# A change to a kernel

A Trainium2 kernel in raw Bass. Each change is traced through the code before it is run; then its result is given, and at the end why.

## The inputs

From the reference program:

~~~python
kernel_name = 'mk_conv_attn_hybrid_d2_conv_nchw512_r4_aa1917'
~~~

The reference program's inputs, by name, type and shape:

~~~text
x: float32 [4, 128, 16, 16]
L0_conv_wf: float32 [32, 128]
L0_conv_bf: float32 [32]
L0_conv_gf: float32 [32]
L0_conv_betaf: float32 [32]
L0_conv_mf: float32 [32]
L0_conv_vf: float32 [32]
L0_conv_wg: float32 [32, 128]
L0_conv_bg: float32 [32]
L0_conv_gg: float32 [32]
L0_conv_betag: float32 [32]
L0_conv_mg: float32 [32]
L0_conv_vg: float32 [32]
L0_conv_wh: float32 [32, 128]
L0_conv_bh: float32 [32]
L0_conv_wv: float32 [128, 32]
L0_conv_bv: float32 [128]
L1_attn_Wk: float32 [128, 128]
L1_attn_bk: float32 [128]
L1_attn_Wq: float32 [128, 128]
L1_attn_bq: float32 [128]
L1_attn_Wv: float32 [128, 128]
L1_attn_bv: float32 [128]
L1_ffn_Wg: float32 [128, 8]
L1_ffn_W1: float32 [8, 128, 512]
L1_ffn_W2: float32 [8, 512, 128]
~~~

## The kernel

This version passes the check below. Parts that the changes do not touch are left out, as marked.

~~~python
import concourse.bass as bass
from concourse import mybir
from contextlib import ExitStack
def conv_attention_moe_kernel(
    nc: bass.Bass,
    x: bass.AP,
    wf: bass.AP, bf: bass.AP, gf: bass.AP, betaf: bass.AP, mf: bass.AP, vf: bass.AP,
    wg: bass.AP, bg: bass.AP, gg: bass.AP, betag: bass.AP, mg: bass.AP, vg: bass.AP,
    wh: bass.AP, bh: bass.AP, wv: bass.AP, bv: bass.AP,
    Wk: bass.AP, bk: bass.AP, Wq: bass.AP, bq: bass.AP, Wv: bass.AP, bvalue: bass.AP,
    Wgate: bass.AP, W1: bass.AP, W2: bass.AP,
    out: bass.AP,
):
    fp32 = mybir.dt.float32
    fp16 = mybir.dt.float16
# ... lines 16 to 21 left out
    B, C, H, W = x.shape
    N = H * W
    P = 128
    A = N // P
    T = B * A
    MID = wf.shape[0]
    E, _, F = W1.shape
    FC = F // P
    NH = 2
# ... lines 31 to 37 stand in the diff
    TOPS = 8
    BN_EPS = 1e-5
    LN_EPS = 1e-5
    NEG = -1e30
    XS = 16.0
    WS = 256.0
# ... lines 44 to 54 stand in the diff
    GS = 256.0
# ... lines 56 to 61 stand in the diff
    def half(h):
# ... lines 63 to 88 stand in the diff
        branches_high:3 rec0:0 attention_low:0 max0:2 max0:3 rec0:1 add0:0 stats0:0 aggr0:0
        add0:1 stats0:1 rec0:2 aggr0:1 norm0:0 rec0:3 value_bias_low:0 norm0:1 normT_copy:0
# ... lines 91 to 105 stand in the diff
            step, k = word.split(":")
            yield step, int(k)
    ctx = ExitStack()
    with ctx:
        def sb(name, shape, dt=fp32):
            return ctx.enter_context(nc.sbuf_tensor(name, shape, dt))
        def sb_in(place, name, shape, dt=fp32):
            return place.enter_context(nc.sbuf_tensor(name, shape, dt))
        def sem(name):
            return ctx.enter_context(nc.semaphore(name))
# ... lines 116 to 137 left out
        ident = sb("ident", [P, P])
# ... lines 139 to 177 left out
        rec1 = sb("rec1", [P, T])
        prob1 = sb("prob1", [P, B, LW])
        t1 = sb("t1", [P, T, P])
        st1 = sb("st1", [P, T, 6])
        mv1 = sb("mv1", [P, T, 2])
# ... lines 183 to 189 stand in the diff
        gap = sb("gap", [P, T, 1])
        tanh = sb("tanh", [P, T, 1])
        g = sb("g", [P, 2, T])
        gw = sb("gw", [P, 2, T, E])
        gate = sb("gate", [P, T, E])
        oh = sb("oh", [P, 2, T, E])
        chosen = sb("chosen", [P, ST, E], fp16)
        whole = sb("whole", [P, E])
        before = sb("before", [P, E + 1, E])
        fill = sb("fill", [P, E + 1, E])
        first = sb("first", [P, E + 1])
# ... lines 201 to 223 left out
        slot_gate = sb("slot_gate", [P, NB])
        row_half = rows[:, :, 0:LEAD + P].bitcast(fp16)
        row_z = row_half[:, :, META:META + 2 * P]
        row_meta = rows[:, :, LEAD + P:LEAD + ROW]
        picked = sb("picked", [P, GB, 2])
        W1f = sb("W1f", [P, E, F])
# ... lines 230 to 235 stand in the diff
            xl = sb_in(attention, "xl", [P, B, N], fp16)
            fg = sb_in(attention, "fg", [MK, 2, 2, N])
# ... lines 238 to 240 left out
        with ExitStack() as experts:
            xg = sb_in(experts, "xg", [P, NB - GB, ROW])
            pick = sb_in(experts, "pick", [P, PR, SN], fp16)
            xz = sb_in(experts, "xz", [P, 2, 2 * P], fp16)
# ... lines 245 to 250 stand in the diff
        slot_z = xg[:, :, 0:P].bitcast(fp16)
        slot_meta = xg[:, :, P:ROW]
        bank = [ctx.enter_context(nc.psum_tensor(f"bank{i}", [P, 512], fp32)) for i in range(8)]
        pS = pPT = pU = pYT = pKQ = pL = pR = pZ = bank[0:4]
        pV = [bank[4], bank[5], bank[4], bank[5]]
# ... lines 256 to 273 stand in the diff
        bn_in = sem("bn_in")
# ... lines 275 to 279 left out
        w_in = [sem(f"w_in{e}") for e in range(E)]
# ... lines 281 to 350 left out
        zT_done = sem("zT_done")
# ... lines 352 to 360 left out
        zT_ready = sem("zT_ready")
        rows_high_ready = sem("rows_high_ready")
        rows_low_ready = sem("rows_low_ready")
# ... lines 364 to 368 left out
        chosen_ready = sem("chosen_ready")
# ... lines 370 to 373 left out
        gate_row_ready = sem("gate_row_ready")
# ... lines 375 to 380 stand in the diff
        row_ready = sem("row_ready")
        slot_at_ready = sem("slot_at_ready")
        meta_ready = sem("meta_ready")
# ... lines 384 to 391 left out
        outl_ready = sem("outl_ready")
        sum_done = sem("sum_done")
        total_ready = sem("total_ready")
        total_dve = sem("total_dve")
        dense_ready = sem("dense_ready")
        w1h_ready = sem("w1h_ready")
        w1l_ready = sem("w1l_ready")
        ws_ready = sem("ws_ready")
        wl_pool = sem("wl_pool")
        up_done = sem("up_done")
        hid_ready = sem("hid_ready")
        down_done = sem("down_done")
# ... lines 404 to 413 stand in the diff
            return picked[:, n, 0:1] if n < GB else slot_meta[:, n - GB, 0:1]
        def w1_low(e):
            return (wl_pool, e + 1) if e < POOL_WEIGHTS else (w1l_ready, e - POOL_WEIGHTS + 1)
# ... lines 417 to 421 left out
        def _(sync):
# ... lines 423 to 436 left out
            for e in range(E):
                sync.dma_start(W1f[:, e, :], W1[e, :, :]).then_inc(w_in[e], 16)
                sync.dma_start(W2f[:, e, :].rearrange("p (c d) -> p c d", c=FC),
                               W2[e, :, :].rearrange("(c p) d -> p c d", p=P)).then_inc(w_in[e], 16)
            sync.wait_ge(zero_row_set, 1)
            sync.dma_start(rows_dram.rearrange("(n p) c -> p n c", p=P)[:, GB:NB, :],
                           zero_row[:, :].unsqueeze(1).broadcast_to([P, NB - GB, ROW])).then_inc(zeros_out, 16)
            sync.wait_ge(scattered, 16 * 2 * ST)
            for q in range(len(LOADS)):
                r = slice(sum(LOADS[:q]), sum(LOADS[:q + 1]))
# ... lines 447 to 460 stand in the diff
            pool.memset(ident[:, :], 0.0).then_inc(zero_set, 1)
# ... lines 462 to 521 left out
            def rstd(b, mv, ve, rs, mv_ready, ve_ready, rs_ready):
                r = slice(A * b, A * b + A)
                pool.wait_ge(mv_ready, b + 1)
                pool.tensor_scalar(ve[:, r], mv[:, r, 1], LN_EPS, None, ALU.add).then_inc(ve_ready, 1)
# ... lines 526 to 529 left out
            def residual(b):
                r = slice(A * b, A * b + A)
                pool.wait_ge(y_ready, b + 1)
# ... lines 533 to 545 stand in the diff
                pool.wait_ge(zeros_out, 16)
# ... lines 547 to 551 left out
            def branches_low(b):
                pool.wait_ge(fgh_ready, b + 1)
                for w, r in ((0, 2), (1, 1)):
                    q = slice(r * MID, (r + 1) * MID)
                    last = pool.tensor_tensor(fg3[q, b, w, :], fg[q, b % 2, w, :], fg3[q, b, w, :],
                                              ALU.subtract)
                last.then_inc(fg3_ready, 1)
# ... lines 559 to 566 stand in the diff
                pool.tensor_tensor(W1l[:, e, :], W1f[:, e, :], W1h[:, e, :], ALU.subtract).then_inc(wl_pool, 1)
            steps = {"weights_scale": weights_scale, "first_weights_low": first_weights_low,
                     "branches_low": branches_low, "bn_pow": bn_pow, "rstd0": rstd_0,
                     "residual": residual, "rstd1": rstd_1, "slot_constants": slot_constants, "first_constants": first_constants, "scatter": scatter,
# ... lines 571 to 576 stand in the diff
            def tokens_high(h):
                act.wait_ge(x_in[h], 16)
                act.activation(xh[:, half(h), :], xT[:, half(h), :], ACT.Copy).then_inc(xh_ready, 1)
            def attention_high(_):
                act.wait_ge(attnw_in, ATTNW_IN)
                act.activation(awh[:, :], aw[:, :], ACT.Copy, scale=WS).then_inc(awh_ready, 1)
            def value_bias_high(_):
                act.wait_ge(bias_row_in, 32)
                act.activation(value_bias[:, :], bvalue_rows[:, :], ACT.Copy,
                               scale=WS).then_inc(value_bias_h_ready, 1)
# ... lines 587 to 591 left out
            def branch_copy(h):
                r = slice(h * HT, (h + 1) * HT)
                act.wait_ge(hv_done, h + 1)
                act.activation(hv[:, r, :].rearrange("p t n -> p (t n)"), pHV[h][:, :], ACT.Copy,
                               scale=1.0 / WS).then_inc(hv_ready, 1)
# ... lines 597 to 615 left out
            def norm_high(b):
                act.wait_ge(yT_done, b + 1)
                act.activation(yTh[:, b, :], pYT[b][:, 0:N], ACT.Copy, scale=XS).then_inc(yTh_ready, 1)
            def keys_copy(b):
                act.wait_ge(kq_done, b + 1)
                act.activation(kT[:, b, :], pKQ[b][:, 0:N], ACT.Identity,
                               scale=1.0 / (XS * WS), bias=bias_cols[:, 0:1]).then_inc(kq_ready, 1)
                act.activation(qT[:, b, :], pKQ[b][:, N:2 * N], ACT.Identity,
                               scale=1.0 / (XS * WS), bias=bias_cols[:, 1:2]).then_inc(kq_ready, 1)
            def exp_1(b):
                act.wait_ge(nmax1_ready, A * (b + 1))
                for a in range(A):
                    i = A * b + a
# ... lines 629 to 634 stand in the diff
            def rows_high(b):
                r = sorted_tiles(b)
                act.wait_ge(z_ready, b + 1)
                act.activation(row_z[:, r, 0:P], z[:, DT + r.start:DT + r.stop, :],
                               ACT.Copy).then_inc(rows_high_ready, 1)
            def tanhs(_):
# ... lines 641 to 655 stand in the diff
                act.activation(outh[:, n % YR, :], pDN[n % 2][:, 0:P], ACT.Copy,
                               scale=slot_gate[:, n:n + 1]).then_inc(outh_ready, 1)
            def total_copy():
                act.wait_ge(sum_done, NB)
                act.activation(total[:, 2 * N:3 * N], bank[3][:, 0:N], ACT.Copy).then_inc(total_ready, 1)
                act.activation(total[:, 3 * N:4 * N], bank[3][:, N:2 * N], ACT.Copy).then_inc(total_ready, 1)
            def weights(e):
                if e < POOL_WEIGHTS:
                    act.wait_ge(ws_ready, e + 1)
                else:
# ... lines 666 to 678 stand in the diff
                    act.wait_ge(turn_done, n - 1)
                act.activation(xz[:, n % 2, :], pGET[:, META:META + 2 * P], ACT.Copy).then_inc(xz_ready, 1)
            steps = {"tokens_high": tokens_high, "branch_copy": branch_copy, "tokens_copy": tokens_copy,
# ... lines 682 to 688 stand in the diff
                block(n)
            for n in range(NB - 2, NB):
# ... lines 691 to 693 left out
        def _(dve):
# ... lines 695 to 814 left out
            def scale_values(b):
# ... lines 816 to 835 left out
            def top_two(k):
                r = ROUTED[k]
                dve.wait_ge(rt_done, k + 1)
                for i in range(r.start, r.stop):
                    dve.max(top[:, i, :], pRT[k][:, (i - r.start) * E:(i - r.start + 1) * E]).then_inc(top_ready, 1)
                dve.wait_ge(top_ready, r.stop)
# ... lines 842 to 848 stand in the diff
                index = topi[:, :, 0:2].rearrange("p t k -> p k t").unsqueeze(3).broadcast_to([P, 2, T, E])
                lane = iota_e[:, :].unsqueeze(1).unsqueeze(1).broadcast_to([P, 2, T, E])
                dve.wait_ge(iota_set, 1)
                dve.tensor_tensor(oh[:, :, :, :], index, lane, ALU.is_equal).then_inc(oh_ready, 1)
                dve.wait_ge(oh_ready, 1)
                dve.tensor_tensor(chosen[:, :, :], oh[:, 0, DT:T, :], oh[:, 1, DT:T, :],
                                  ALU.add).then_inc(chosen_ready, 1)
            def gates(_):
                dve.wait_ge(tanh_ready, 1)
                dve.tensor_scalar(g[:, 0, :], tanh[:, :, 0], -0.5, 0.5, ALU.mult, ALU.add).then_inc(g_ready, 1)
                dve.tensor_scalar(g[:, 1, :], tanh[:, :, 0], 0.5, 0.5, ALU.mult, ALU.add).then_inc(g_ready, 1)
                dve.tensor_scalar(row_meta[:, :, 1], tanh[:, DT:T, 0], -0.5, 0.5, ALU.mult,
                                  ALU.add).then_inc(meta_ready, 1)
                dve.tensor_copy(row_meta[:, :, 2], tanh[:, DT:T, 0]).then_inc(meta_ready, 1)
            def gate_rows(_):
                dve.wait_ge(g_ready, 2)
                dve.tensor_tensor(gw[:, :, :, :], oh[:, :, :, :], g[:, :, :].unsqueeze(3).broadcast_to([P, 2, T, E]),
                                  ALU.mult).then_inc(gw_ready, 1)
                dve.wait_ge(gw_ready, 1)
                dve.tensor_tensor(gate[:, :, :], gw[:, 0, :, :], gw[:, 1, :, :], ALU.add).then_inc(gate_ready, 1)
                dve.wait_ge(gate_ready, 1)
                dve.wait_ge(token_set, 2)
                dve.tensor_scalar(row_half[:, :, 1:1 + E], gate[:, DT:T, :], GS, None,
                                  ALU.mult).then_inc(gate_row_ready, 1)
                dve.wait_ge(gate_row_ready, 1)
                dve.scalar_tensor_tensor(out=row_half[:, :, 2 + E:2 + 2 * E], in0=gate[:, DT:T, :], scalar=GS,
                                         in1=row_half[:, :, 1:1 + E], op0=ALU.mult,
# ... lines 876 to 887 stand in the diff
                if n >= PR:
# ... lines 889 to 893 left out
            def gathered(n):
# ... lines 895 to 897 left out
                dve.tensor_reduce(picked[:, n, :], parts[:, 0:2 + n:1 + n, :], AX.X, ALU.add).then_inc(picked_ready, 1)
# ... lines 899 to 901 left out
            def first_slots(_):
# ... lines 903 to 916 left out
            def slots(_):
# ... lines 918 to 932 left out
            def blocks(_):
# ... lines 934 to 938 left out
                with nc.allow_low_precision(reason="counts of at most E - 1"):
                    dve.tensor_reduce(block_row[:, :], passed[:, :, :], AX.X, ALU.add).then_inc(row_ready, 1)
            def slot_gates(_):
# ... lines 942 to 946 left out
                dve.tensor_tensor(more[:, :], second[:, :], slot_meta[:, :, 2], ALU.mult).then_inc(slot_step, 1)
                dve.wait_ge(slot_step, 11)
                dve.tensor_tensor(slot_gate[:, GB:NB], more[:, :], slot_meta[:, :, 1],
                                  ALU.add).then_inc(slot_gate_ready, 1)
# ... lines 951 to 960 stand in the diff
                    dve.wait_ge(sum_done, n - GR + 1)
# ... lines 962 to 973 stand in the diff
                if n + 1 < GB:
                    turn_copy(n + 1)
# ... lines 976 to 979 left out
                if n + 2 == GB + 1:
                    dense_copy(n + 2)
                spread_tokens(n)
# ... lines 983 to 1009 stand in the diff
                     "fold_prepare": fold_prepare, "fold_copy": fold_copy,
                     "max0": max_0, "rec0": rec_0, "add0": add_0,
                     "stats0": stats_0, "aggr0": aggr_0, "norm0": norm_0, "normT_copy": normT_copy,
                     "max1": max_1, "rec1": rec_1,
                     "scale_values": scale_values, "add1": add_1, "stats1": stats_1, "aggr1": aggr_1,
# ... lines 1015 to 1021 stand in the diff
                block(n)
            for n in range(NB - 2, NB):
# ... lines 1024 to 1026 left out
        def _(pe):
# ... lines 1028 to 1139 left out
            def logits(b):
# ... lines 1141 to 1150 left out
            def read(b):
# ... lines 1152 to 1157 left out
            def finalT(b):
# ... lines 1159 to 1162 left out
                last.then_inc(zT_done, 1)
            def route(k):
                pe.wait_ge(attnw_in, ATTNW_IN)
                pe.wait_ge(vals_ready, B)
                r = ROUTED[k]
                pe.wait_ge(zT_ready, r.stop // A)
# ... lines 1169 to 1171 left out
                last.then_inc(rt_done, 1)
# ... lines 1173 to 1179 stand in the diff
                    last = pe.matmul(o[:, i + 1:ST + 1, :], all_ones[:, :],
                                     chosen[:, i:i + 1, :].broadcast_to([P, ST - i, E]),
                                     start=False, stop=(i == ST - 1), skip_group_check=True)
                last.then_inc(places_done, 1)
# ... lines 1184 to 1189 stand in the diff
            expert = {n: n for n in range(E)}
            def experts_of(q):
                pe.wait_ge(row_ready, 1)
                _, values = nc.values_load_multi_w_load_instructions(
# ... lines 1194 to 1197 left out
            def turn(n):
# ... lines 1199 to 1206 left out
                else:
                    pe.wait_ge(xg_in[load_of(n)], 16)
                    if n == GB:
                        pe.wait_ge(xz_ready, GB)
                        pe.wait_ge(picked_ready, GB)
                    else:
                        pe.wait_ge(zg_ready, n - 1)
                    rows_of = slot_z[:, n - GB, :]
# ... lines 1215 to 1243 stand in the diff
                    pe.wait_ge(rows_high_ready, B)
                    pe.wait_ge(rows_low_ready, B)
                    pe.wait_ge(gate_row_ready, 2)
                    pe.wait_ge(topi_ready, T - A)
                else:
                    pe.wait_ge(xz_ready, n)
# ... lines 1250 to 1255 left out
            def up_block(n):
                e = expert[n]
# ... lines 1258 to 1264 stand in the diff
                    pe.matmul(o, W1h[:, e, ch], zg[:, n % XR, 0:P], start=True, stop=False)
                    pe.matmul(o, W1h[:, e, ch], zg[:, n % XR, P:2 * P], start=False, stop=False)
                    last = pe.matmul(o, W1l[:, e, ch], zg[:, n % XR, 0:P], start=False, stop=True)
# ... lines 1268 to 1278 stand in the diff
                pe.wait_ge(spread_ready, n + 1)
# ... lines 1280 to 1284 left out
            def block(n):
# ... lines 1286 to 1291 stand in the diff
                    turn(n + 2)
# ... lines 1293 to 1298 left out
            steps = {"convsT": convsT, "convs": convs, "bnT": bnT, "foldT": foldT, "fold": fold_convs,
# ... lines 1300 to 1306 stand in the diff
            for n in range(NB):
# ... lines 1308 to 1337 left out
~~~

## The check

Each version is built for the chip and then run in the instruction-level simulator with its race detector on. The run must end, and the outputs must be finite and agree with the reference within bounds. A version can fail by a data race, a semaphore race, a deadlock, NaN or inf, wrong values, a read of memory that it has not written, or a refusal by the build. The simulator fills memory that was never written with NaN and refuses most reads of bytes that still belong to an earlier tile.

## Change 1, to the kernel above

~~~diff
--- before.py
+++ after.py
@@ -31,7 +31,7 @@
     HBT = B // NH
     HT = T // NH
     HN = HT * P
-    DT = 1
+    DT = 2
     DN = DT * P
     ST = T - DT
     SN = ST * P
@@ -44,11 +44,12 @@
     x_v = x.rearrange("b c h w -> c b (h w)")
     out_v = out.rearrange("b c h w -> c b (h w)")
     NB = (2 * SN + E * (P - 1)) // P
-    NBR = 16
+    NBR = 12
     assert NB - E < NBR
     S = NB * P
     ROW = P + 4
-    GB = 5
+    GB = 3
+    NF = 4
     LOADS = (2, 3, 4, 4, 3)
     assert GB + sum(LOADS) == NB
     META = 2 * (E + 1)
@@ -56,6 +57,8 @@
     LEAD = META // 2
     BIG = 1.5 * 2.0 ** 30
     XR, GR, YR, PR = 3, 4, 2, 2
+    UNITS = E * FC
+    LAG = 3
     rows_dram = nc.dram_tensor("rows_dram", [S, ROW], fp32).ap()
     def row(v, n=1):
         return v.rearrange("(a n) -> a n", a=n)
@@ -63,26 +66,29 @@
         return slice(h * HBT, (h + 1) * HBT)
     HB = 4
     LOW = 32
-    POOL_WEIGHTS = 3
-    SCALED_FIRST = 2
+    POOL_WEIGHTS = 2
+    W2_ORDER = (4, 5, 6, 7, 0, 1, 2, 3)
     TENSOR_ORDER = """
         tokens:0 convsT:0 bnT:0 convs:0 convs:1 convs:2 foldT:0 convs:3 scores:0 fold:0
         scores:1 tokens:1 probsT:0 branch:0 scores:2 probsT:1 scores:3 mix:0 mix:1 probsT:2
         branch:1 probsT:3 normT:0 mix:2 normT:1 mix:3 keys:0 values:0 keys:1 logits:0
         normT:2 values:1 logits:1 normT:3 keys:2 values:2 read:0 logits:2 keys:3 read:1
-        values:3 logits:3 finalT:0 read:2 dense_up:0 finalT:1 read:3 dense_up:1 dense_down:0 finalT:2
-        dense_up:2 finalT:3 route:0 route:1 dense_down:1 dense_up:3 places:0 dense_down:2 dense_up:4
-        dense_down:3 dense_up:5 residual:0 dense_down:4 gather:0 dense_up:6 dense_down:5 turn:0 dense_up:7
-        gather:1 dense_down:6 dense_down:7"""
+        values:3 logits:3 finalT:0 read:2 finalT:1 read:3 unit:0 route:0 unit:1 unit:2 finalT:2
+        unit:3 finalT:3 route:1 unit:4 route:2 unit:5 unit:6 places:0 unit:7 unit:8 unit:9 unit:10
+        unit:11 unit:12 unit:13 unit:14 unit:15 unit:16 unit:17 unit:18 unit:19 unit:20 residual:0
+        unit:21 unit:22 unit:23 unit:24 unit:25 gather:0 unit:26 unit:27 unit:28 turn:0 unit:29
+        gather:1 unit:30 unit:31"""
     SCALAR_ORDER = """
         tokens_high:0 tokens_high:1 relus:0 relus:1 relus:2 tokens_copy:0 relus:3 exp0:0
         tokens_copy:1 attention_high:0 exp0:1 probsT_copy:0 branch_copy:0 probsT_copy:1
         exp0:2 exp0:3 probsT_copy:2 branch_copy:1 value_bias_high:0 probsT_copy:3
         norm_high:0 norm_high:1 keys_copy:0 keys_copy:1 weights:0 norm_high:2 exp1:0
-        norm_high:3 keys_copy:2 exp1:1 weights:1 keys_copy:3 exp1:2 turned_copy:0 exp1:3 dense:0
-        turned_copy:1 rows_high:0 rows_high:1 dense:1 turned_copy:2 rows_high:2 turned_copy:3 rows_high:3
-        dense:2 tanh:0 dense:3 dense:4 weights:2 dense:5 weights:3 gathered:0 dense:6 weights:4
-        dense:7 gathered:1 weights:5"""
+        norm_high:3 keys_copy:2 exp1:1 weights:1 keys_copy:3 exp1:2 weights:2 exp1:3 final_copy:0
+        turned_copy:0 turned_copy:1 unit:0 rows_high:1 unit:1 unit:2 turned_copy:2 rows_high:2 unit:3
+        turned_copy:3 rows_high:3 unit:4 unit:5 unit:6 weights:3 unit:7 tanh:0 unit:8 unit:9 weights:4
+        unit:10 unit:11 unit:12 weights:5 unit:13 unit:14 unit:15 weights:6 unit:16 unit:17
+        unit:18 weights:7 unit:19 unit:20 unit:21 unit:22 down_weights:4 unit:23 unit:24 unit:25
+        gathered:0 unit:26 down_weights:5 unit:27 unit:28 unit:29 gathered:1 unit:30 unit:31 down_weights:6"""
     VECTOR_ORDER = """
         convs_copy:0 tokens_split:0 bn_copy:0 bn_fold:0 tokens_split:1 branches_high:0
         branches_high:1 fold_prepare:0 branches_high:2 max0:0 fold_copy:0 max0:1
@@ -91,15 +97,17 @@
         add0:2 stats0:2 normT_copy:1 aggr0:2 add0:3 stats0:3 aggr0:3 norm0:2 max1:0 norm0:3
         normT_copy:2 rec1:0 scale_values:0 max1:1 normT_copy:3 add1:0 rec1:1 scale_values:1
         stats1:0 max1:2 aggr1:0 add1:1 stats1:1 aggr1:1 rec1:2 norm1:0 max1:3 scale_values:2
-        norm1:1 rec1:3 scale_values:3 add1:2 stats1:2 aggr1:2 add1:3 stats1:3 aggr1:3
-        norm1:2 norm1:3 top_two:0 top_two:1 chosen:0 gates:0 gate_rows:0 places:0 first_slots:0 pick:0 slots:0
-        pick:1 gathered:0 blocks:0 turn_copy:0 weights_low:3 gate_output:0 gathered:1 weights_low:4"""
+        norm1:1 tokens_low:0 rec1:3 scale_values:3 add1:2 stats1:2 aggr1:2 add1:3 stats1:3 aggr1:3
+        norm1:2 norm1:3 weights_low:2 top_two:0 top_two:1 top_two:2 chosen:0 weights_low:3 gates:0
+        places:0 first_slots:0 slots:0 gate_rows:0 weights_low:4 gate_output:0 blocks:0 pick:0
+        weights_low:5 pick:1 gate_output:2 weights_low:6 weights_low:7 gate_output:4
+        gathered:0 down_weights_low:4 turn_copy:0 gathered:1 down_weights_low:5 gate_output:6"""
     GPSIMD_ORDER = """
         bn_pow:0 branches_low:0 branches_low:1 branches_low:2 branches_low:3 first_constants:0
         rstd0:0 rstd0:1 weights_scale:0 rstd0:2 rstd0:3 residual:0 residual:1 weights_scale:1
         slot_constants:0 first_weights_low:0 rstd1:0 rstd1:1 residual:2 residual:3 first_weights_low:1
-        rstd1:2 rstd1:3 rows_low:0 rows_low:1 rows_low:2 rows_low:3 weights_scale:2 first_weights_low:2
-        scatter:0 scatter:1 scatter:2 scatter:3 scatter:4 scatter:5 scatter:6"""
+        rstd1:2 rstd1:3 rows_low:1 rows_low:2 rows_low:3 scatter:0 scatter:1 scatter:2 scatter:3
+        scatter:4 scatter:5"""
     WARM_UP = 4
     def in_order(order):
         for word in order.split():
@@ -183,7 +191,9 @@
         ve1 = sb("ve1", [P, T])
         rstd1 = sb("rstd1", [P, T])
         z = sb("z", [P, T, P])
-        acc = sb("acc", [P, P])
+        acc = sb("acc", [P, DT, P])
+        zh = sb("zh", [P, DN], fp16)
+        zl = sb("zl", [P, DN], fp16)
         zT = sb("zT", [P, T * P])
         top = sb("top", [P, T, TOPS])
         topi = sb("topi", [P, T, TOPS], u32)
@@ -230,6 +240,9 @@
         W2f = sb("W2f", [P, E, F])
         W1h = sb("W1h", [P, E, F], fp16)
         W1l = sb("W1l", [P, E, F], fp16)
+        W2hl = sb("W2hl", [P, E, FC, 2, P], fp16)
+        hidh = sb("hidh", [P, HB, FC * P], fp16)
+        hidl = sb("hidl", [P, HB, FC * P], fp16)
         with ExitStack() as attention:
             xT = sb_in(attention, "xT", [P, B, N])
             xh = sb_in(attention, "xh", [P, B, N], fp16)
@@ -245,6 +258,7 @@
             zg = sb_in(experts, "zg", [P, XR, 2 * P], fp16)
             spread = sb_in(experts, "spread", [P, GR, SN], fp16)
             outh = sb_in(experts, "outh", [P, YR, P], fp16)
+            rest = sb_in(experts, "rest", [P, YR, P])
             outl = sb_in(experts, "outl", [P, YR, P], fp16)
             total = sb_in(experts, "total", [P, T * P])
             hid = sb_in(experts, "hid", [P, HB, FC * P])
@@ -256,18 +270,18 @@
         pFG = bank[0:4]
         pX = [bank[5], bank[4]]
         pHV = [bank[6], bank[6]]
-        pRT = [bank[5], bank[4]]
+        pRT = [bank[5], bank[2], bank[4]]
         pWF, pBN, pWV, pFOLD = bank[2], bank[3], bank[4], bank[6]
         pWARM = bank[7]
         pUP = [bank[0], bank[1]]
         pDN = [bank[6], bank[7]]
-        S2 = 3
+        S2 = ST - 4
         pSUM = [bank[2][:, i * P:(i + 1) * P] for i in range(S2)] + \
                [bank[3][:, i * P:(i + 1) * P] for i in range(ST - S2)]
         pSUMS = ((bank[2][:, 0:S2 * P], slice(0, S2 * P)), (bank[3][:, 0:(ST - S2) * P], slice(S2 * P, SN)))
         pGET = bank[5]
         pTURN = [bank[4], bank[5]]
-        ROUTED = (slice(0, T - A), slice(T - A, T))
+        ROUTED = (slice(0, T - 2 * A), slice(T - 2 * A, T - A), slice(T - A, T))
         PLACES = slice(A * E, (A + ST + 1) * E)
         x_in = [sem(f"x_in{h}") for h in range(NH)]
         wfg_in = sem("wfg_in")
@@ -375,6 +389,14 @@
         pick_ready = sem("pick_ready")
         gather_done = sem("gather_done")
         xz_ready = sem("xz_ready")
+        zh_ready = sem("zh_ready")
+        zl_ready = sem("zl_ready")
+        w2h_ready = sem("w2h_ready")
+        w2l_ready = sem("w2l_ready")
+        high_ready = sem("high_ready")
+        low_pool = sem("low_pool")
+        low_dve = sem("low_dve")
+        rest_ready = sem("rest_ready")
         picked_ready = sem("picked_ready")
         block_gate_ready = sem("block_gate_ready")
         slot_step = sem("slot_step")
@@ -404,10 +426,15 @@
         acc_added = sem("acc_added")
         out_stored = sem("out_stored")
         block = ctx.enter_context(nc.Block())
+        def low_block(n):
+            return (low_pool if n % 2 else low_dve), len(range(NF + (n - NF) % 2, n + 1, 2))
+        def dense_out(e):
+            return pDN[e // 2 % 2][:, e % 2 * DN:(e % 2 + 1) * DN]
         def load_of(n):
             return next(q for q in range(len(LOADS)) if n - GB < sum(LOADS[:q + 1]))
         def sorted_tiles(b):
             return slice(max(A * b, DT) - DT, A * (b + 1) - DT)
+        SB0 = DT // A
         def turn_bank(n):
             return pTURN[0] if n < GB else pTURN[(n - GB + 1) % 2]
         def token_of(n):
@@ -447,14 +474,15 @@
                 sync.dma_start(xg[:, r, :], rows_dram.rearrange("(n p) c -> p n c", p=P)[:, GB + r.start:GB + r.stop, :]
                                ).then_inc(xg_in[q], 16)
             sync.wait_ge(dense_ready, 1)
-            sync.dma_start(out_v[:, 0, 0:P], total[:, 0:P]).then_inc(out_stored, 16)
+            sync.dma_start(out_v[:, 0, 0:DN], total[:, 0:DN]).then_inc(out_stored, 16)
             sync.wait_ge(total_dve, 1)
-            sync.dma_start(out_v[:, 0, P:N], total[:, P:N]).then_inc(out_stored, 16)
+            if DN < N:
+                sync.dma_start(out_v[:, 0, DN:N], total[:, DN:N]).then_inc(out_stored, 16)
             sync.dma_start(out_v[:, 1, :], total[:, N:2 * N]).then_inc(out_stored, 16)
             for k in range(2):
                 sync.wait_ge(total_ready, k + 1)
                 sync.dma_start(out_v[:, 2 + k, :], total[:, (2 + k) * N:(3 + k) * N]).then_inc(out_stored, 16)
-            sync.wait_ge(out_stored, 16 * 5)
+            sync.wait_ge(out_stored, 16 * (5 if DN < N else 4))
         @block.gpsimd
         def _(pool):
             pool.memset(warm_b[:, :], 0.0).then_inc(warm_set, 1)
@@ -533,13 +561,19 @@
                 pool.tensor_tensor(ty[:, r, :], t0[:, r, :], y[:, r, :], ALU.add).then_inc(ty_ready, 1)
             def rstd_1(b):
                 rstd(b, mv1, ve1, rstd1, mv1_ready, ve1_ready, rstd1_ready)
+            def block_low(n):
+                if n % 2:
+                    pool.wait_ge(hid_ready, UNITS + n + 1)
+                    pool.wait_ge(down_done, UNITS + n - HB + 1)
+                    pool.tensor_tensor(hidl[:, n % HB, :], hid[:, n % HB, :], hidh[:, n % HB, :],
+                                       ALU.subtract).then_inc(low_pool, 1)
             def rows_low(b):
                 r = sorted_tiles(b)
-                pool.wait_ge(rows_high_ready, b + 1)
+                pool.wait_ge(rows_high_ready, b - SB0 + 1)
                 pool.tensor_tensor(row_z[:, r, P:2 * P], z[:, DT + r.start:DT + r.stop, :], row_z[:, r, 0:P],
                                    ALU.subtract).then_inc(rows_low_ready, 1)
             def scatter(i):
-                pool.wait_ge(rows_low_ready, (DT + i) // A + 1)
+                pool.wait_ge(rows_low_ready, (DT + i) // A - SB0 + 1)
                 pool.wait_ge(token_set, 2)
                 pool.wait_ge(meta_ready, 3)
                 pool.wait_ge(slot_at_ready, 1)
@@ -559,8 +593,6 @@
                 pool.wait_ge(fg3_ready, b + 1)
             def weights_scale(e):
                 pool.wait_ge(w_in[e], 32)
-                if e >= SCALED_FIRST:
-                    pool.wait_ge(up_done, e + 1)
                 pool.tensor_scalar(W1f[:, e, :], W1f[:, e, :], WS, None, ALU.mult).then_inc(ws_ready, 1)
             def first_weights_low(e):
                 pool.wait_ge(w1h_ready, e + 1)
@@ -571,6 +603,8 @@
                      "rows_low": rows_low}
             for step, k in in_order(GPSIMD_ORDER):
                 steps[step](k)
+            for n in range(NF, NB):
+                block_low(n)
         @block.scalar
         def _(act):
             act.dma_start(wg_s[:, :], wg).then_inc(wfg_in, 16)
@@ -629,6 +663,13 @@
                     lo, hi = (0, N) if a == 0 else (N, LW)
                     act.activation(prob1[:, b, lo:hi], pL[b][:, lo:hi], ACT.Exp,
                                    bias=nmax1[:, i:i + 1], accum_out=sum1[:, i:i + 1]).then_inc(prob1_ready, 1)
+            def final_copy(_):
+                act.wait_ge(zT_done, 1)
+                act.activation(zh[:, :], pZ[0][:, 0:DN], ACT.Copy, scale=XS).then_inc(zh_ready, 1)
+            def down_weights(e):
+                act.wait_ge(w_in[e], 32)
+                act.activation(W2hl[:, e, :, 0, :], W2f[:, e, :].rearrange("p (c d) -> p c d", c=FC), ACT.Copy,
+                               scale=WS).then_inc(w2h_ready, 1)
             def turned_copy(b):
                 act.wait_ge(zT_done, b + 1)
                 act.activation(zT[:, b * N:(b + 1) * N], pZ[b][:, 0:N], ACT.Copy).then_inc(zT_ready, 1)
@@ -641,15 +682,20 @@
                 act.wait_ge(gap_ready, 1)
                 act.activation(tanh[:, :, :], gap[:, :, :], ACT.Tanh, scale=0.5).then_inc(tanh_ready, 1)
             def block(n):
-                hidden(E + n, 1.0 / WS)
+                act.wait_ge(up_done, UNITS + n + 1)
+                act.wait_ge(down_done, UNITS + n - HB + 1)
+                if n >= NF:
+                    act.activation(hidh[:, n % HB, :], pUP[n % 2][:, :], ACT.Silu,
+                                   scale=1.0 / WS).then_inc(high_ready, 1)
+                act.activation(hid[:, n % HB, :], pUP[n % 2][:, :], ACT.Silu, scale=1.0 / WS).then_inc(hid_ready, 1)
                 if n + 2 < GB:
                     gathered(n + 2)
                 if n >= 2:
                     out_high(n - 2)
-                if n + 6 < E:
-                    weights(n + 6)
+                if n + 3 < E:
+                    down_weights(W2_ORDER[n + 3])
             def out_high(n):
-                act.wait_ge(down_done, E + n + 1)
+                act.wait_ge(down_done, UNITS + n + 1)
                 act.wait_ge(*((block_gate_ready, n + 1) if n < GB else (slot_gate_ready, 1)))
                 if n >= YR:
                     act.wait_ge(sum_done, n - YR + 1)
@@ -666,13 +712,12 @@
                     act.wait_ge(w_in[e], 32)
                 act.activation(W1h[:, e, :], W1f[:, e, :], ACT.Copy,
                                scale=1.0 if e < POOL_WEIGHTS else WS).then_inc(w1h_ready, 1)
-            def hidden(u, scale):
-                act.wait_ge(up_done, u + 1)
-                if u >= HB:
-                    act.wait_ge(down_done, u - HB + 1)
-                act.activation(hid[:, u % HB, :], pUP[u % 2][:, :], ACT.Silu, scale=scale).then_inc(hid_ready, 1)
-            def dense(e):
-                hidden(e, 1.0 / WS if e < SCALED_FIRST else 1.0)
+            def unit(n):
+                act.wait_ge(up_done, n + 1)
+                if n >= HB:
+                    act.wait_ge(down_done, n - HB + 1)
+                act.activation(hid[:, n % HB, 0:DN], pUP[n % 2][:, 0:DN], ACT.Silu,
+                               scale=1.0 / (XS * WS)).then_inc(hid_ready, 1)
             def gathered(n):
                 act.wait_ge(gather_done, n + 1)
                 if n >= 2:
@@ -682,7 +727,8 @@
                      "attention_high": attention_high, "value_bias_high": value_bias_high, "norm_high": norm_high,
                      "relus": relus, "exp0": exp_0, "probsT_copy": probsT_copy, "keys_copy": keys_copy,
                      "exp1": exp_1, "turned_copy": turned_copy, "rows_high": rows_high, "tanh": tanhs,
-                     "weights": weights, "dense": dense, "gathered": gathered}
+                     "weights": weights, "unit": unit, "final_copy": final_copy, "down_weights": down_weights,
+                     "gathered": gathered}
             for step, k in in_order(SCALAR_ORDER):
                 steps[step](k)
             for n in range(NB):
@@ -842,7 +888,7 @@
                 for i in range(r.start, r.stop):
                     dve.max_index(topi[:, i, :], top[:, i, :],
                                   pRT[k][:, (i - r.start) * E:(i - r.start + 1) * E]).then_inc(topi_ready, 1)
-                if k == 1:
+                if k == len(ROUTED) - 1:
                     dve.tensor_tensor(gap[:, :, :], top[:, :, 1:2], top[:, :, 0:1], ALU.subtract).then_inc(gap_ready, 1)
             def chosen_experts(_):
                 dve.wait_ge(topi_ready, T)
@@ -876,12 +922,23 @@
                                          op1=ALU.subtract).then_inc(gate_row_ready, 1)
             def places(_):
                 dve.wait_ge(places_done, 1)
-                o = pRT[1][:, PLACES].rearrange("p (t e) -> p t e", e=E)
+                o = pRT[2][:, PLACES].rearrange("p (t e) -> p t e", e=E)
                 dve.scalar_tensor_tensor(out=rank[:, :, :], in0=o[:, 0:ST, :], scalar=1.0, in1=chosen[:, :, :],
                                          op0=ALU.add, op1=ALU.mult).then_inc(rank_ready, 1)
                 dve.tensor_scalar(whole[:, :], o[:, ST, :], float(P), P / 2 - 0.5 - P, ALU.max,
                                   ALU.add).then_inc(counts_read, 1)
                 dve.wait_ge(rank_ready, 1)
+            def tokens_low(_):
+                dve.wait_ge(zh_ready, 1)
+                dve.wait_ge(zT_ready, 1)
+                dve.scalar_tensor_tensor(out=zl[:, :], in0=pZ[0][:, 0:DN], scalar=XS, in1=zh[:, :],
+                                         op0=ALU.mult, op1=ALU.subtract).then_inc(zl_ready, 1)
+            def down_weights_low(e):
+                dve.wait_ge(w2h_ready, W2_ORDER.index(e) + 1)
+                dve.scalar_tensor_tensor(out=W2hl[:, e, :, 1, :],
+                                         in0=W2f[:, e, :].rearrange("p (c d) -> p c d", c=FC), scalar=WS,
+                                         in1=W2hl[:, e, :, 0, :], op0=ALU.mult,
+                                         op1=ALU.subtract).then_inc(w2l_ready, 1)
             def pick_slots(n):
                 dve.wait_ge(rank_ready, 1)
                 dve.wait_ge(slots_set, 7)
@@ -951,10 +1008,10 @@
             def turn_copy(n):
                 dve.wait_ge(turn_done, n + 1)
                 if n >= XR:
-                    dve.wait_ge(up_done, E + n - XR + 1)
+                    dve.wait_ge(up_done, UNITS + n - XR + 1)
                 dve.tensor_copy(zg[:, n % XR, :], turn_bank(n)[:, 0:2 * P]).then_inc(zg_ready, 1)
             def dense_copy(n):
-                dve.tensor_copy(total[:, 0:P], turn_bank(n)[:, 2 * P:3 * P]).then_inc(dense_ready, 1)
+                dve.tensor_copy(total[:, 0:DN], turn_bank(n)[:, 2 * P:2 * P + DN]).then_inc(dense_ready, 1)
             def spread_tokens(n):
                 dve.wait_ge(*((picked_ready, n + 1) if n < GB else (xg_in[load_of(n)], 16)))
                 if n >= GR:
@@ -962,12 +1019,22 @@
                 dve.tensor_scalar(spread[:, n % GR, :], token_row[:, :], token_of(n), None,
                                   ALU.is_equal).then_inc(spread_ready, 1)
             def out_low(n):
+                gate_of = slot_gate[:, n:n + 1]
                 dve.wait_ge(outh_ready, n + 1)
                 if n >= YR:
                     dve.wait_ge(sum_done, n - YR + 1)
-                dve.scalar_tensor_tensor(out=outl[:, n % YR, :], in0=pDN[n % 2][:, 0:P], scalar=slot_gate[:, n:n + 1],
+                if n < NF:
+                    dve.scalar_tensor_tensor(out=outl[:, n % YR, :], in0=pDN[n % 2][:, 0:P], scalar=gate_of,
+                                             in1=outh[:, n % YR, :], op0=ALU.mult,
+                                             op1=ALU.subtract).then_inc(outl_ready, 1)
+                    return
+                dve.scalar_tensor_tensor(out=rest[:, n % YR, :], in0=pDN[n % 2][:, 0:P], scalar=gate_of,
                                          in1=outh[:, n % YR, :], op0=ALU.mult,
-                                         op1=ALU.subtract).then_inc(outl_ready, 1)
+                                         op1=ALU.subtract).then_inc(rest_ready, 1)
+                dve.wait_ge(rest_ready, n - NF + 1)
+                dve.scalar_tensor_tensor(out=outl[:, n % YR, :], in0=pDN[n % 2][:, P:2 * P], scalar=gate_of,
+                                         in1=rest[:, n % YR, :], op0=ALU.mult,
+                                         op1=ALU.add).then_inc(outl_ready, 1)
             def block(n):
                 if n + 2 < GB:
                     pick_slots(n + 2)
@@ -982,28 +1049,32 @@
                 spread_tokens(n)
                 if n + 2 < GB:
                     gathered(n + 2)
-                if n == 0:
-                    gate_output(4)
-                if n + 5 < E:
-                    weights_low(n + 5)
+                if n >= NF and n % 2 == 0:
+                    dve.wait_ge(hid_ready, UNITS + n + 1)
+                    dve.wait_ge(down_done, UNITS + n - HB + 1)
+                    dve.tensor_tensor(hidl[:, n % HB, :], hid[:, n % HB, :], hidh[:, n % HB, :],
+                                      ALU.subtract).then_inc(low_dve, 1)
                 if n >= 2:
                     out_low(n - 2)
+                if n + 2 < E:
+                    down_weights_low(W2_ORDER[n + 2])
             def total_copy():
                 dve.wait_ge(sum_done, NB)
-                dve.tensor_copy(total[:, P:2 * N], bank[2][:, 0:S2 * P]).then_inc(total_dve, 1)
+                dve.tensor_copy(total[:, DN:2 * N], bank[2][:, 0:S2 * P]).then_inc(total_dve, 1)
             def weights_low(e):
                 dve.wait_ge(w1h_ready, e + 1)
                 dve.scalar_tensor_tensor(out=W1l[:, e, :], in0=W1f[:, e, :], scalar=WS, in1=W1h[:, e, :],
                                          op0=ALU.mult, op1=ALU.subtract).then_inc(w1l_ready, 1)
             def gate_output(first):
-                dve.wait_ge(down_done, first + 4)
+                dve.wait_ge(down_done, (first + 2) * FC)
                 dve.wait_ge(gate_ready, 1)
-                for e in range(first, first + 4):
+                for e in range(first, first + 2):
                     if e:
-                        dve.wait_ge(acc_added, e)
-                    dve.scalar_tensor_tensor(out=acc[:, :], in0=pDN[e // 4][:, e % 4 * P:(e % 4 + 1) * P],
-                                             scalar=gate[:, 0, e:e + 1], in1=acc[:, :] if e else t1[:, 0, :],
-                                             op0=ALU.mult, op1=ALU.add).then_inc(acc_added, 1)
+                        dve.wait_ge(acc_added, DT * e)
+                    for i in range(DT):
+                        dve.scalar_tensor_tensor(out=acc[:, i, :], in0=dense_out(e)[:, i * P:(i + 1) * P],
+                                                 scalar=gate[:, i, e:e + 1], in1=(acc if e else t1)[:, i, :],
+                                                 op0=ALU.mult, op1=ALU.add).then_inc(acc_added, 1)
             steps = {"tokens_split": tokens_split, "value_bias_low": value_bias_low,
                      "attention_low": attention_low, "branches_high": branches_high,
                      "convs_copy": convs_copy, "bn_copy": bn_copy, "bn_fold": bn_fold,
@@ -1015,7 +1086,8 @@
                      "norm1": norm_1, "top_two": top_two, "chosen": chosen_experts, "gates": gates,
                      "gate_rows": gate_rows, "places": places, "pick": pick_slots, "first_slots": first_slots,
                      "slots": slots, "gathered": gathered, "turn_copy": turn_copy, "blocks": blocks,
-                     "gate_output": gate_output, "weights_low": weights_low}
+                     "gate_output": gate_output, "weights_low": weights_low, "tokens_low": tokens_low,
+                     "down_weights_low": down_weights_low}
             for step, k in in_order(VECTOR_ORDER):
                 steps[step](k)
             for n in range(NB):
@@ -1173,7 +1245,7 @@
             def places(_):
                 pe.wait_ge(chosen_ready, 1)
                 pe.wait_ge(slots_set, 7)
-                o = pRT[1][:, PLACES].rearrange("p (t e) -> p t e", e=E)
+                o = pRT[2][:, PLACES].rearrange("p (t e) -> p t e", e=E)
                 pe.matmul(o[:, 0:ST, :], earlier[:, :], chosen[:, :, :], start=True, stop=False,
                           skip_group_check=True)
                 for i in range(ST):
@@ -1184,6 +1256,7 @@
             def residual(_):
                 pe.wait_ge(t1_ready, B)
                 pe.wait_ge(zT_ready, B)
+                pe.wait_ge(chosen_ready, 1)
                 for i in range(ST):
                     pe.matmul(pSUM[i], t1[:, DT + i, :], ident[:, :],
                               start=(i in (0, S2)), stop=False, skip_group_check=True)
@@ -1215,29 +1288,42 @@
                 pe.wait_ge(identh_ready, 1)
                 o = turn_bank(n)
                 if n == GB + 1:
-                    pe.wait_ge(acc_added, E)
-                    pe.transpose(o[:, 2 * P:3 * P], acc[:, :], ident[:, :])
+                    pe.wait_ge(acc_added, DT * E)
+                    for i in range(DT):
+                        pe.transpose(o[:, (2 + i) * P:(3 + i) * P], acc[:, i, :], ident[:, :])
                 elif n == GB + 3:
                     pe.wait_ge(dense_ready, 1)
                 pe.matmul(o[:, 0:P], rows_of[:, 0:P], identh[:, :], start=True, stop=True)
                 pe.matmul(o[:, P:2 * P], rows_of[:, P:2 * P], identh[:, :], start=True,
                           stop=True).then_inc(turn_done, 1)
-            def dense_up(e):
-                if e < SCALED_FIRST:
-                    pe.wait_ge(ws_ready, e + 1)
-                pe.wait_ge(w_in[e], 32)
-                pe.wait_ge(zT_ready, e % 2 + 1)
-                if e >= 2:
-                    pe.wait_ge(hid_ready, e - 1)
-                for c in range(FC):
-                    last = pe.matmul(pUP[e % 2][:, c * P:(c + 1) * P], W1f[:, e, c * P:(c + 1) * P], zT[:, 0:P],
-                                     start=True, stop=True)
-                last.then_inc(up_done, 1)
-            def dense_down(e):
-                pe.wait_ge(hid_ready, e + 1)
-                for c in range(FC):
-                    last = pe.matmul(pDN[e // 4][:, e % 4 * P:(e % 4 + 1) * P], hid[:, e % HB, c * P:(c + 1) * P],
-                                     W2f[:, e, c * P:(c + 1) * P], start=(c == 0), stop=(c == FC - 1))
+            def unit(n):
+                e, c = n // FC, n % FC
+                if n == 0:
+                    pe.wait_ge(zl_ready, 1)
+                if c == 0:
+                    pe.wait_ge(*w1_low(e))
+                if n >= 2:
+                    pe.wait_ge(hid_ready, n - 1)
+                else:
+                    pe.wait_ge(zT_ready, n + 1)
+                ch = slice(c * P, (c + 1) * P)
+                o = pUP[n % 2][:, 0:DN]
+                pe.matmul(o, W1h[:, e, ch], zh[:, :], start=True, stop=False)
+                pe.matmul(o, W1h[:, e, ch], zl[:, :], start=False, stop=False)
+                pe.matmul(o, W1l[:, e, ch], zh[:, :], start=False, stop=True).then_inc(up_done, 1)
+                if n >= LAG:
+                    down(n - LAG)
+            def down(n):
+                e, c = n // FC, n % FC
+                if c == 0 and e >= 4 and e % 2 == 0:
+                    pe.wait_ge(acc_added, DT * (e - 2))
+                pe.wait_ge(hid_ready, n + 1)
+                o = dense_out(e)
+                for i in range(DT):
+                    t = slice(i * P, (i + 1) * P)
+                    last = pe.matmul(o[:, t], hid[:, n % HB, t], W2f[:, e, c * P:(c + 1) * P],
+                                     start=(c == 0 and i == 0), stop=(c == FC - 1 and i == DT - 1),
+                                     skip_group_check=True)
                 last.then_inc(down_done, 1)
             def gather(n):
                 if n == 0:
@@ -1258,7 +1344,7 @@
                 if n < E:
                     pe.wait_ge(*w1_low(n))
                 pe.wait_ge(zg_ready, n + 1)
-                pe.wait_ge(hid_ready, E + n - 1)
+                pe.wait_ge(hid_ready, UNITS + n - 1)
                 for c in range(FC):
                     ch = slice(c * P, (c + 1) * P)
                     o = pUP[n % 2][:, ch]
@@ -1268,11 +1354,24 @@
                 last.then_inc(up_done, 1)
             def down_block(n):
                 e = expert[n]
-                pe.wait_ge(*((outl_ready, n - 1) if n >= 2 else (acc_added, 4 * (n + 1))))
-                pe.wait_ge(hid_ready, E + n + 1)
+                o = pDN[n % 2]
+                pe.wait_ge(*((outl_ready, n - 1) if n >= 2 else (acc_added, DT * (E - 2 + 2 * n))))
+                if n < NF:
+                    pe.wait_ge(hid_ready, UNITS + n + 1)
+                    for c in range(FC):
+                        last = pe.matmul(o[:, 0:P], hid[:, n % HB, c * P:(c + 1) * P],
+                                         W2f[:, e, c * P:(c + 1) * P], start=(c == 0), stop=(c == FC - 1))
+                    last.then_inc(down_done, 1)
+                    return
+                pe.wait_ge(w2l_ready, W2_ORDER.index(n) + 1 if n < E else E)
+                pe.wait_ge(high_ready, n - NF + 1)
                 for c in range(FC):
-                    last = pe.matmul(pDN[n % 2][:, 0:P], hid[:, (E + n) % HB, c * P:(c + 1) * P],
-                                     W2f[:, e, c * P:(c + 1) * P], start=(c == 0), stop=(c == FC - 1))
+                    pe.matmul(o[:, 0:2 * P].rearrange("p (k d) -> p k d", k=2), hidh[:, n % HB, c * P:(c + 1) * P],
+                              W2hl[:, e, c, :, :], start=(c == 0), stop=False, skip_group_check=True)
+                pe.wait_ge(*low_block(n))
+                for c in range(FC):
+                    last = pe.matmul(o[:, 0:P], hidl[:, n % HB, c * P:(c + 1) * P], W2hl[:, e, c, 0, :],
+                                     start=False, stop=(c == FC - 1), skip_group_check=True)
                 last.then_inc(down_done, 1)
             def add_back(n):
                 pe.wait_ge(outl_ready, n + 1)
@@ -1286,6 +1385,8 @@
                 if n >= E - 2 and (n - E + 2) % 4 == 0 and (n - E + 2) // 4 < NBR // 4:
                     experts_of((n - E + 2) // 4)
                 up_block(n)
+                if n < LAG:
+                    down(UNITS - LAG + n)
                 if n + 1 < GB:
                     turn(n + 1)
                 if GB <= n + 2 < NB:
@@ -1300,7 +1401,7 @@
                      "tokens": tokens, "branch": branch, "scores": scores, "probsT": probsT, "mix": mix,
                      "normT": normT, "keys": keys, "values": values, "logits": logits,
                      "read": read, "finalT": finalT, "route": route, "places": places, "residual": residual,
-                     "dense_up": dense_up, "dense_down": dense_down, "gather": gather, "turn": turn}
+                     "unit": unit, "gather": gather, "turn": turn}
             warm_up(WARM_UP)
             for step, k in in_order(TENSOR_ORDER):
                 steps[step](k)
~~~

### Trace

1. Hunks in the diff's order.
- Constants: `DT` 1→2, `NBR` 16→12, `GB` 5→3, new `NF`, `UNITS`, `LAG`, `POOL_WEIGHTS` 3→2, `W2_ORDER`.
- Four engine orders: `dense*` becomes `unit`; `final_copy`, `tokens_low`, `down_weights`, `down_weights_low` and `route:2` appear; `rows_high:0`, `rows_low:0` and `scatter:6` go.
- SBUF: `acc` gains a `DT` dimension; new `zh`, `zl`, `W2hl`, `hidh`, `hidl`, `rest`.
- PSUM: `pRT` becomes banks 5, 2, 4; `S2 = ST - 4`; `ROUTED` has three slices.
- Eight new semaphores; helpers `low_block`, `dense_out`, `SB0`.
- sync: the stores of `total` use `DN`.
- gpsimd: `block_low`; `rows_low` and `scatter` wait with `- SB0`; the scale wait on `up_done` goes.
- scalar: `final_copy`, `down_weights`, `unit`, a new `block`.
- vector: `tokens_low`, `down_weights_low`, two-part `out_low`, `gate_output` over two experts.
- tensor: `residual` wait, `turn` with `DT` transposes, `unit`/`down`, `up_block`, `down_block`, and the tail of `down` units in `block`.

2. Sizes. The stores name `out_v[:, 0]`, `[:, 1]` and `[:, 2 + k]` for k in 0..1, and the orders run `keys:0` to `keys:3`, so B = 4. `total_copy` puts `bank[3][:, 0:N]` and `[:, N:2 * N]` in a 512-column bank; with N = 256, A = 2 and T = 8, `DT = 2` gives ST = 6 and SN = 768. E = 8 from `W2_ORDER`, and `unit:31` gives UNITS = 32, FC = 4. NB = (1536 + 1016)//128 = 19, and GB + sum(LOADS) = 3 + 16 = 19, so that assert holds. NB - E = 11 < 12 holds as well. S2 = 2: bank 2 carries two tiles and bank 3 four, which matches `total[:, DN:2 * N]`, 256 columns.

3. Do the new PSUM users overlap old readers? `unit:0` writes bank 0, which is `pZ[0]`. It waits `zl_ready` 1, and `tokens_low` is behind both `zh_ready` 1 and `zT_ready` 1, so both ScalarE reads and the VectorE read are finished. `unit:1` writes bank 1 after `zT_ready` 2. `unit:2` returns to bank 0 after `hid_ready` 1. `route:1` goes to bank 2 after `zT_ready` 6//2 = 3, when `turned_copy:2` has read `pZ[2]`. `residual` reuses bank 2 behind `pe.wait_ge(chosen_ready, 1)`, and `chosen` follows `topi_ready` T. No unordered pair shows here.

4. Does the dense accumulation keep its partial sums? `dense_out(0)` is bank 6 columns 0:256. Its `start=(c == 0 and i == 0)` clears the bank's bits, the Trainium skill's PSUM page states, not its data. The i = 1 matmul finds clear bits and overwrites; c = 1..3 add. For e = 1 the clear falls on the finished sum of e = 0, whose data remains. For e = 4, `pe.wait_ge(acc_added, 4)` lets `gate_output:0` read bank 6 first. The values hold.

5. Do the units advance? `unit:4` on ScalarE waits `down_done` 1; `down(0)` is issued in PE's `unit:3`. `unit:8` waits `w1_low(2)` = (`w1l_ready`, 1), from `weights_low:2`. `unit:16` needs `w1l_ready` 3, from `weights_low:4`, fed by `weights:4` after ScalarE's `unit:9`. `down(16)`, in `unit:19`, needs `acc_added` 4 from `gate_output:0`, which waits `down_done` 8, supplied by `down(7)` in `unit:10`. `unit:24` needs expert 6's low weights, `w1l_ready` 5, from `weights_low:6`, after `gate_output:2` with `down_done` 16; `down(15)` comes in `unit:18`. The printed chain reaches PE's `unit:25`; the omitted bodies of the slot steps are the only unseen link.

6. Row steps with `DT = 2`. `sorted_tiles(0)` is slice(0, 0), empty, which explains dropping `rows_high:0`. `sorted_tiles(1)` is slice(0, 2), `sorted_tiles(3)` is slice(4, 6). Each call increments once: `ACT.Copy).then_inc(rows_high_ready, 1)`. SCALAR_ORDER now names `rows_high:1`, `:2`, `:3`, so the final count is 3. GPSIMD_ORDER names `rows_low:1`, `:2`, `:3`, so `rows_low_ready` ends at 3.

7. Do the consumers use the shifted counts? SB0 = 2//2 = 1. `rows_low(1)` waits `rows_high_ready` 1, and `rows_low(3)` waits 3: reachable. `scatter(0)` waits (2+0)//2 - 1 + 1 = 1, and `scatter(5)` waits 7//2 = 3: reachable. Those two were shifted.

8. The third consumer is PE's `gather`. The hunk `-1215,29` ends at line 1243 with `if n == 0:`, and the next hunk starts at 1258. The lines right after, printed in the kernel and unchanged, are `pe.wait_ge(rows_high_ready, B)` and `pe.wait_ge(rows_low_ready, B)`. B is 4. Before the change four `rows_high` steps and four `rows_low` steps ran, so 4 was met. Now each count stops at 3. No other printed line increments either semaphore, and the ScalarE step is the only named producer of the first.

9. TENSOR_ORDER holds `gather:0` after `unit:25`, so this wait is on PE's straight path. PE stops there. ScalarE then runs to `gathered:0` and waits `gather_done` 1, with `unit:26` behind it. VectorE's `gate_output:4` waits `down_done` 24, but PE has issued only down(0) to down(22), 23 increments. Nothing that remains can raise `rows_high_ready` to 4, since all its steps are already executed. The stall is permanent on any schedule.

10. Remaining places, briefly. `topi_ready, T - A` = 6 still covers `pRT[0]` (tiles 0..3) in bank 5. `w2l_ready`, `low_dve` and `low_pool` are reached only after the stalled gather. Reordering of `W2hl` weights by `W2_ORDER` matches: `down_weights:4`, `:5`, `:6`, then `W2_ORDER[n + 3]` from block 0. SBUF grows by 16 KiB for `W2hl` and 8 KiB for `hidh` and `hidl`; the total cannot be formed from the printed lines. In `experts`, `rest` adds 1024 B, while `spread` and `pick` shrink by 1536 B.

11. Weighing. The wait in `gather:0` on a count of 4 that only three increments feed is certain on every schedule. No build refusal or earlier race was found in the printed lines; space is the one thing left open. The forecast is a hang at `gather:0`.

Verdict before the run: it deadlocks (chance of passing: 3 in 100).

### Result

The version deadlocked.

~~~text
DeadlockException: Deadlock detected!
simulate(): machine quiescent with 6 timeline(s) still parked — deadlock:
  Core 0: PE is stuck at I-1880 (EventSemaphore, just before kernel.py:1339): rows_high_ready (Sem198) is 3 and must be >= 4. Everything found on this core that adds to it has run; ACT I-437 (Activation, kernel.py:679) is the last in program order.
  Core 0: ACT is stuck at I-519 (Activation, kernel.py:725): gather_done (Sem212) is 0 and must be >= 1. PE I-1887 (Matmult, kernel.py:1339) would add 1, but comes 7 instructions after I-1880, where PE is stuck; 2 more instructions would add to it.
  Core 0: PL is stuck at I-299 (EventSemaphore, just before kernel.py:568): hid_ready (Sem250) is 26 and must be >= 38. ACT I-522 (Activation, kernel.py:719) would add 1, but comes 2 instructions after I-519, where ACT is stuck; 24 more instructions would add to it.
  Core 0: DVE is stuck at I-1050 (EventSemaphore, just before kernel.py:1075): down_done (Sem251) is 23 and must be >= 24. PE I-1894 (Matmult, kernel.py:1324) would add 1, but comes 12 instructions after I-1880, where PE is stuck; 27 more instructions would add to it.
  Core 0: SP is stuck at I-98 (DMACopy, kernel.py:477): dense_ready (Sem244) is 0 and must be >= 1. DVE I-1122 (TensorCopy, kernel.py:1014) would add 1, but comes 44 instructions after I-1050, where DVE is stuck.
~~~

## Trying a fix

Step 8 found the fault: PE's line has `rows_high_ready` at 3 against 4, and `rows_low_ready, B` behind it has the same slip. Both waits must use `B - SB0`. A cycle lies behind them. VectorE's `gate_output:6` waits `down_done` 32 and stands before its `block(0)`, where `turn_copy(1)` is issued. The orders supply 29 of those counts, through `down(28)` in `unit:31`. The added line in PE's `block(n)` spreads `down(29)` to `down(31)` over three blocks, yet `up_block(1)` waits `zg_ready` 2, which `turn_copy(1)` gives. PE would stop with 30 done. Issuing all three downs in `block(0)` breaks this cycle; moving `gate_output:6` later would rest on left-out calls of `gather` and `down_block`.

~~~diff
--- before.py
+++ after.py
@@ -1328,6 +1328,6 @@
             def gather(n):
                 if n == 0:
-                    pe.wait_ge(rows_high_ready, B)
-                    pe.wait_ge(rows_low_ready, B)
+                    pe.wait_ge(rows_high_ready, B - SB0)
+                    pe.wait_ge(rows_low_ready, B - SB0)
                     pe.wait_ge(gate_row_ready, 2)
                     pe.wait_ge(topi_ready, T - A)
@@ -1386,6 +1386,7 @@
                     experts_of((n - E + 2) // 4)
                 up_block(n)
-                if n < LAG:
-                    down(UNITS - LAG + n)
+                if n == 0:
+                    for k in range(UNITS - LAG, UNITS):
+                        down(k)
                 if n + 1 < GB:
                     turn(n + 1)
~~~

Both row counts reach 3, so `gather:0` can proceed after every row half is written. In PE's `block(0)`, `down(31)` needs only `hid_ready` 32 from ScalarE's `unit:31`, so `gate_output:6` gets its 32 and `turn_copy(1)` follows. The order of the `down_done` increments is unchanged, so the slot waits on `hid` keep their meaning. The remaining risk is a race or a wrong count in the later blocks, which have not run yet. Chance of passing: 81 in 100.

The patched version gave wrong values.

~~~text
output 0 (4, 128, 16, 16): relative error 3.917e+01 (under 2e-2 is asked for); farthest at (3, 117, 7, 0): -520.7408447265625 for -2.510552167892456
~~~

### A second try, on top of the first

The first try's deadlocks are gone: the run ends, and wrong values that they hid now show, -520.74 for -2.51 at batch 3. Change 1's `down_weights` and `down_weights_low` scale `W2hl` by `WS`, 256. For n >= `NF`, `down_block` multiplies `hidh` and `hidl` by it, so `pDN` holds 256 times the product. `out_high` and `out_low` apply only `slot_gate`, whose printed sum carries no 1/`WS`. One lacking division fits: 256x + y = -520.74 and x + y = -2.51 give x near -2.03, y near -0.48. Blocks below `NF` use unscaled `W2f`. The factor must go before the sum mixes both kinds. `spread` is per block, and 1/256 is exact in fp16.

~~~diff
--- before.py
+++ after.py
@@ -1017,6 +1017,7 @@
                 if n >= GR:
                     dve.wait_ge(sum_done, n - GR + 1)
-                dve.tensor_scalar(spread[:, n % GR, :], token_row[:, :], token_of(n), None,
-                                  ALU.is_equal).then_inc(spread_ready, 1)
+                dve.tensor_scalar(spread[:, n % GR, :], token_row[:, :], token_of(n),
+                                  1.0 if n < NF else 1.0 / WS, ALU.is_equal,
+                                  ALU.mult).then_inc(spread_ready, 1)
             def out_low(n):
                 gate_of = slot_gate[:, n:n + 1]
~~~

Blocks from `NF` on now add gate times product times 256, divided by 256 in the 0-or-1/256 matrix; blocks below keep 0-or-1. The values in `outh` stay far below the fp16 limit at the sizes seen. No semaphore or count moves. It rests on `add_back`, partly left out, likely multiplying `outh` and `outl` by `spread`, and on the instruction taking a pointer scalar beside an immediate. A second wrong factor could remain. Chance of passing: 88 in 100.

The patched version passed the check.

The pass confirms the missing division by `WS`, and adding 1/256 in `spread` cures the fault while both weight halves stay scaled. That `slot_gate` and `add_back` hold no other factor was a guess at left-out lines, which the pass supports. The row counts never ran without the `down(29)` to `down(31)` hunk, so its cycle rests on the code alone; the hunk gives up interleaving those downs with blocks. The calls of `down_block` are left out, and two points of the first try rest on them: that PE would stop with 30 done and not 31, which is short of 32 either way, and that the order of the `down_done` increments is unchanged. In the patch all 32 unit downs come before any `down_block`, as the waits on `UNITS + n + 1` need. The patched version was not run on a chip.

## Why change 1 failed

Three rules decide the case, and all follow from the code. A wait above the total of its increments never ends; with `DT` = 1, all four row steps ran on each semaphore. The Trainium skill's page on debugging hangs lists unsatisfiable semaphore waits as a cause, so a chip would hang too.

A wait must not need work that its own engine's queue holds behind it, directly or through another engine. The old vector `block(0)` called `gate_output(4)` after its turn copy, and its downs all stood in the tensor order, ahead of the blocks.

A scale put on a matmul operand must be taken out once before its product joins unscaled ones. The old `down_block` used plain `W2f` for every block, so nothing was owed. A chip would do the same multiplication and would give wrong values as well.

The trace in hindsight. The forecast of a hang was right. Steps 6 to 8 decided it, and step 9 predicted the 23 downs. Step 5 left the omitted slot bodies open; PE reaching `gather:0` settles that, and the finished build settles the space doubt of step 11.

The trace listed the tail of `down` units but did not run it against `gate_output:6`, so it missed the cycle, which no run showed by itself. Step 10 checked the order of the `W2hl` weights but not their scale. That was the third fault, and the first try missed it too; it showed once the run could end.

To carry over. When a change alters how often a step runs, as when its range becomes empty and it leaves the orders, recount that step's semaphore and check every wait on it, including waits in functions whose lines the change leaves untouched. Follow work moved behind a loop through every engine that waits for it, and follow each new scale factor to the line that removes it.
